# A change to a kernel

A Trainium2 kernel in Tile for eight cores. Each change is traced through the code before it is run; then its result is given, and at the end why.

## The inputs

From the reference program:

~~~python
kernel_name = 'mk_adj_resnorm_d2_adj_r2_8fed75'
_drawn_inputs = setup_float32
def setup_float32(seed: int=0):
    np.random.seed(seed)
    _w = jnp.asarray
    def _rec_inputs():
        import jax
        import jax.numpy as jnp
        _gk = jax.random.key(0)
        x = -0.0005207 + 1.001 * jax.random.normal(jax.random.fold_in(_gk, 1), (8192, 128), jnp.float32)
        _a = jax.random.bernoulli(jax.random.fold_in(_gk, 2), 0.000976562, (8192, 8192))
        _a = jnp.logical_or(_a, jnp.eye(8192, dtype=bool))
        _af = _a.astype(jnp.float32)
        _af = _af * jax.random.uniform(jax.random.fold_in(_gk, 3), (8192, 8192), jnp.float32, 0.05, 1)
        adj = _af
        return (x, adj)
    x, adj = _rec_inputs()
    def _L0_gnn_setup():
        import jax, jax.numpy as jnp
        import numpy as np
        IN_DIM = 128
        OUT_DIM = 128
        N = 8192
        key = jax.random.key(0)
        k_x, k_adj, k_w, k_b = jax.random.split(key, 4)
        x = jax.random.normal(k_x, (N, IN_DIM), dtype=jnp.float32)
        adj = jax.random.uniform(k_adj, (N, N), dtype=jnp.float32)
        bound = 1.0 / np.sqrt(2 * IN_DIM)
        W = jax.random.uniform(k_w, (OUT_DIM, 2 * IN_DIM), dtype=jnp.float32, minval=-bound, maxval=bound)
        b = jax.random.uniform(k_b, (OUT_DIM,), dtype=jnp.float32, minval=-bound, maxval=bound)
        return {'x': x, 'adj': adj, 'W': W, 'b': b}
    _L0_gnn_all = _L0_gnn_setup()
    _L0_gnn_in = {k: v for k, v in _L0_gnn_all.items() if k in ('W', 'b')}
    del _L0_gnn_all
    def _L1_gnn_setup():
        import jax, jax.numpy as jnp
        import numpy as np
        ALPHA = 0.1
        N, F = (8192, 128)
        key = jax.random.key(0)
        k1, k2, k3 = jax.random.split(key, 3)
        x = jax.random.normal(k1, (N, F), dtype=jnp.float32)
        adj = jax.random.uniform(k2, (N, N), dtype=jnp.float32)
        h = jax.random.normal(k3, (N, F), dtype=jnp.float32)
        return {'x': x, 'adj': adj, 'h': h}
    _L1_gnn_all = _L1_gnn_setup()
    _L1_gnn_in = {k: v for k, v in _L1_gnn_all.items() if k in ('h',)}
    del _L1_gnn_all
    return {'x': x, 'adj': adj, 'L0_gnn_W': _L0_gnn_in['W'], 'L0_gnn_b': _L0_gnn_in['b'], 'L1_gnn_h': _L1_gnn_in['h']}
def setup_float32(seed=0):
    import zlib
    import numpy as np
    out = dict(_drawn_inputs(seed))
    spreads = {}
    factors = {}
    for name, (base, spread) in spreads.items():
        noise = np.random.default_rng([zlib.crc32(name.encode()), seed]).standard_normal(out[name].shape)
        drawn = base * np.exp(spread * noise) if base else spread * noise
        out[name] = jnp.asarray(drawn.astype(out[name].dtype))
    for name, factor in factors.items():
        out[name] = (out[name] * factor).astype(out[name].dtype)
    return out
def setup_inputs():
    return {k: jnp.asarray(v).astype(jnp.bfloat16) for k, v in setup_float32(0).items()}
~~~

## The kernel

This version passes the check below.

~~~python
from collections import deque
from concourse import bass, mybir
from concourse.masks import make_identity
FP = mybir.dt.float32
BF = mybir.dt.bfloat16
ALU = mybir.AluOpType
ACT = mybir.ActivationFunctionType
ENG = mybir.EngineType
GROUPS = [list(range(8))]
EPS = 1e-5
NQ = 8
FG = ((0, 1), (2, 3), (4, 5), (6,), (7,))
BANK = ((0, 0), (0, 1), (1, 0), (1, 1), (2, 0), (2, 1), (1, 2), (3, 0))
FGOF = {q: g for g, qs in enumerate(FG) for q in qs}
HN = 6
PREFETCH = 3
MM = 0.066
X1_WAIT, X1_LAST = 6.6, 3.8
def pace():
    t, ts = 3.5, []
    for n in range(4 * NQ):
        if n:
            t += 3.2 if n < 4 else 1.55
            if n > 4 and n % 4 == 1:
                t += 1.1 if n == 9 else 0.95
            if n == 28:
                t += 0.8
        ts.append(t)
    return ts
def input_shard_spec():
    return {
        "adj": (("core_a", "core_b"), None),
        "L1_gnn_h": (("core_a", "core_b"), None),
    }
def place(b, k):
    return 6 * b + k if k < 6 else 2 * k + b
def kernel(tc, ins, outs):
    nc = tc.nc
    x, adj, W, b, h = (ins[k] for k in ("x", "adj", "L0_gnn_W", "L0_gnn_b", "L1_gnn_h"))
    out = outs[0]
    pid = nc.sync.partition_id()
    blk = pid // 2
    half = pid % 2
    apid = nc.scalar.partition_id()
    with (
        tc.sbuf_pool(name="const", bufs=1) as cpool,
        tc.sbuf_pool(name="wk", bufs=2) as wk,
        tc.psum_pool(name="pacc", bufs=1) as pacc,
        tc.manual_schedule(engines={ENG.PE, ENG.DVE, ENG.Activation, ENG.SP, ENG.Pool}),
    ):
        idb = cpool.tile([128, 128], BF, name="idb")
        make_identity(nc, idb[:])
        ones = cpool.tile([1, 128], BF, name="ones")
        nc.gpsimd.memset(ones[:], 1.0)
        mhalf = cpool.tile([128, 2], FP, name="mhalf")
        nc.gpsimd.memset(mhalf[:], -0.5)
        epst = cpool.tile([128, 1], FP, name="epst")
        nc.gpsimd.memset(epst[:], EPS)
        eps2 = cpool.tile([128, 1], FP, name="eps2")
        nc.gpsimd.memset(eps2[:], EPS / 0.81)
        seven = cpool.tile([128, 8], FP, name="seven")
        nc.gpsimd.memset(seven[:], 1.0)
        warm = cpool.tile([128, 1], FP, name="warm")
        nc.scalar.activation(warm[:], seven[:, bass.ds(apid, 1)], ACT.Abs_reciprocal_sqrt, bias=epst[:])
        wsb = cpool.tile([128, 256], BF, name="wsb")
        bsb = cpool.tile([1, 128], BF, name="bsb")
        xown = cpool.tile([128, 8, 128], BF, name="xown")
        wT = cpool.tile([128, 2, 128], BF, name="wT")
        xT = cpool.tile([128, 8, 128], BF, name="xT", tag="xT")
        adjT = [cpool.tile([128, 32, 128], FP, name=f"adjT{q}") for q in range(NQ)]
        x1all = [cpool.tile([128, 8, 128], BF, name=f"x1all{q}") for q in range(NQ)]
        x1t = cpool.tile([128, 8, 128], FP, name="x1t")
        adjv = adj[:, :].rearrange("(p s) (a g m) -> s a g p m", p=128, a=4, g=4)
        xv = x[:, :].rearrange("(a p k) d -> a p k d", a=4, k=16)
        hv = h[:, :].rearrange("(p s) d -> p s d", s=16)
        def ln_stats(y, n):
            st = wk.tile([128, n, 6], FP, name=f"st{n}")
            mv = wk.tile([128, n, 2], FP, name=f"mv{n}")
            for k in range(n):
                nc.vector.bn_stats(st[:, k, :], y[:, k, :])
            for k in range(n):
                nc.vector.bn_aggr(mv[:, k, :], st[:, k, :])
            return mv
        def ln_norm_pool(y, mv, dst, n):
            rs = wk.tile([128, n, 1], FP, name=f"rs{n}")
            nc.gpsimd.tensor_scalar(rs[:], mv[:, :, 1:2], EPS, None, ALU.add)
            nc.gpsimd.tensor_tensor(rs[:], rs[:], mhalf[:, 0:n].unsqueeze(2), ALU.pow)
            for k in range(n):
                nc.gpsimd.tensor_scalar(dst[:, k, :], y[:, k, :], mv[:, k, 0:1], rs[:, k, :], ALU.subtract, ALU.mult)
        def ln_norm(y, mv, dst, n, eps=None):
            rs = wk.tile([128, n, 1], FP, name=f"rs{n}")
            nc.scalar.activation(rs[:], mv[:, :, 1:2], ACT.Abs_reciprocal_sqrt, bias=(eps or epst)[:])
            for k in range(n):
                nc.vector.tensor_scalar(dst[:, k, :], y[:, k, :], mv[:, k, 0:1], rs[:, k, :], ALU.subtract, ALU.mult)
        acc = [pacc.tile([128, 4, 128], FP, name=f"acc{i}") for i in range(4)]
        def blockT(q, a, kk):
            return adjT[q][:, a * 8 + kk // 2, :].bitcast(BF).rearrange("p (i e) -> p e i", e=2)[:, kk % 2, :]
        scr = acc[3][:, 0, :]
        wps = [pacc.tile([128, 4, 128], FP, name=f"wp{i}") for i in range(2)]
        todo = sorted(((rc, kc, a) for rc in range(NQ) for kc in range(NQ) for a in range(4)),
                      key=lambda u: (FGOF[u[0]], u[1], u[0], u[2]))
        started, laid, avail = set(), set(), {}
        clk = {"pe": 0.0}
        def l1_mm(rc, kc, a):
            bank, i = BANK[rc]
            for r in (2 * a, 2 * a + 1):
                nc.tensor.matmul(acc[bank][:, i, :], lhsT=blockT(rc, a, place(r % 2, kc)),
                                 rhs=x1all[kc][:, r, :], start=bank not in started and rc != 7,
                                 stop=(kc == NQ - 1 and r == 7), skip_group_check=True)
                started.add(bank)
            clk["pe"] += 2 * MM
        def l1_until(t, most=1000):
            while clk["pe"] < t and most:
                most -= 1
                u = next((u for u in todo if (u[0], u[2]) in laid and clk["pe"] >= avail.get(u[1], 1e9)), None)
                if u is None:
                    nxt = min((v for v in avail.values() if v > clk["pe"]), default=t)
                    clk["pe"] = min(t, nxt)
                else:
                    todo.remove(u)
                    l1_mm(*u)
        st8 = {}
        def send(cc, i, dst, mine):
            inc = cc.remote_dma_broadcast_einops(dst, mine, remote_sem=cc.sems[i], repeat="R p f -> S p R f")
            cc.wait_inc(cc.sems[i], inc, acquire=[dst])
        def epi_a(q):
            y = wk.tile([128, 1, 128], FP, name="y1")
            nc.vector.scalar_tensor_tensor(y[:, 0, :], wps[q // 4][:, q % 4, :], 0.0, xown[:, q, :], ALU.max, ALU.add)
            st8["ln"] = (y, ln_stats(y, 1))
        def epi_b(q):
            x1 = wk.tile([128, 1, 128], BF, name="x1")
            (ln_norm if q == NQ - 1 else ln_norm_pool)(*st8["ln"], x1, 1)
            send(st8["cc"], q, x1all[q][:], x1[:, 0, :])
            if q < HN:
                nc.gpsimd.tensor_copy(x1t[:, q, :], x1[:, 0, :])
            else:
                nc.gpsimd.tensor_add(x1t[:, q, :], x1t[:, q, :], x1[:, 0, :])
        ov = out[:, :].rearrange("(a p s) d -> p a (s d)", a=4, s=16)
        ogs = [cpool.tile([128, 8, len(qs), 128], BF, name=f"og{g}") for g, qs in enumerate(FG)]
        def leave(g, o):
            n, k0 = len(FG[g]), FG[g][0]
            og = ogs[g]
            send(st8["cc"], NQ + g, og[:].rearrange("p r k d -> p r (k d)"), o[:].rearrange("p k d -> p (k d)"))
            if n == 1:
                s = place(0, k0)
                nc.sync.dma_start(out=ov[:, :, s * 128:(s + 2) * 128], in_=og[:].rearrange("p (a b) k d -> p a (b k d)", b=2))
                return
            for bb in range(2):
                s = place(bb, k0)
                nc.sync.dma_start(out=ov[:, :, s * 128:(s + n) * 128],
                                  in_=og[:].rearrange("p (a b) k d -> b p a (k d)", b=2)[bb])
        with (
            tc.sbuf_pool(name="xp", bufs=1) as xpool,
            tc.sbuf_pool(name="nat", bufs=4) as npool,
            tc.collective(replica_groups=GROUPS, shared_outs=[t[:] for t in (*x1all, *ogs)], sems=NQ + len(FG)) as cc,
        ):
            st8["cc"] = cc
            nats = deque()
            def load_x(a):
                nc.sync.dma_start(out=xall[:, a].rearrange("p k d -> p (k d)"),
                                  in_=xv[a].rearrange("p k d -> p (k d)"))
            def load(n):
                if n >= 4 * NQ:
                    return
                q, a = n // 4, n % 4
                if n < 4:
                    load_x(n)
                nt = npool.tile([128, 4, 512], BF, name="nat")
                nc.sync.dma_start(
                    out=nt[:],
                    in_=adjv[bass.ds(place(half, q), 1), a].rearrange("b g (c v) m -> (b g) c v m", v=4))
                nats.append(nt)
                if n == 2:
                    nc.sync.dma_start(out=wsb[:], in_=W[:, :])
                    nc.sync.dma_start(out=bsb[:], in_=b[:].unsqueeze(0))
                if n == 27:
                    hsb = st8["hsb"] = cpool.tile([128, 8, 128], BF, name="hsb", tag="xT")
                    nc.sync.dma_start(out=hsb[:, 0:6, :], in_=hv[:, bass.ds(place(half, 0), 6), :])
                    nc.sync.dma_start(out=hsb[:, 6:8, :],
                                      in_=hv.rearrange("p (k b) d -> b p k d", b=2)[bass.ds(half, 1), :, 6:8, :]
                                      .rearrange("b p k d -> (b p) k d"))
            xall = xpool.tile([128, 4, 16, 128], BF, name="xall")
            for n in range(PREFETCH):
                load(n)
            ts = pace()
            def dummy(k):
                for _ in range(k):
                    nc.tensor.matmul(scr, lhsT=idb[:], rhs=idb[:], start=True, stop=True)
            later = {}
            for n in range(4 * NQ):
                q, a = n // 4, n % 4
                if a == 0:
                    hps = pacc.tile([128, 128], FP, name="hps", tag="hps", bufs=2)
                load(n + PREFETCH)
                nt = nats.popleft()
                for i in range(0, 8, 4):
                    nc.vector.transpose(
                        adjT[q][:, a * 8 + i:a * 8 + i + 4, :].rearrange("p s (t v) -> p v s t", v=4),
                        nt[:].bitcast(FP).rearrange("p v (t s) -> p v s t", s=8)[:, :, i:i + 4])
                l1_until(ts[n])
                if n == 3:
                    for gg in range(2):
                        px = acc[gg][:].rearrange("p k d -> p (k d)").bitcast(BF).rearrange("p (k d) -> p k d", k=8)
                        for k in range(4):
                            nc.tensor.transpose(px[:, k, :], xown[:, gg * 4 + k, :], idb[:])
                        nc.scalar.copy(xT[:, gg * 4:(gg + 1) * 4, :], px[:, 0:4, :])
                if n < 4:
                    dummy((60, 14, 14, 6)[n])
                for kk in range(16):
                    nc.tensor.matmul(hps[:], lhsT=xall[:, a, kk, :], rhs=blockT(q, a, kk),
                                     start=(a == 0 and kk == 0), stop=(a == 3 and kk == 15))
                clk["pe"] = max(clk["pe"], ts[n]) + 16 * MM
                laid.add((q, a))
                if n == 2:
                    xf = xall[:].rearrange("p a s d -> p (a s) d")
                    row0 = apid // 2 * 16
                    nc.scalar.copy(xown[:, 0:6, :], xf[:, bass.ds(row0 + place(apid % 2, 0), 6), :])
                    for k in (6, 7):
                        nc.scalar.copy(xown[:, k, :], xf[:, bass.ds(row0 + place(apid % 2, k), 1), :].rearrange("p s d -> p (s d)"))
                    pw = acc[2][:].rearrange("p k d -> p (k d)").bitcast(BF).rearrange("p (k d) -> p k d", k=8)
                    for k in range(2):
                        nc.tensor.transpose(pw[:, k, :], wsb[:, k * 128:(k + 1) * 128], idb[:])
                    nc.scalar.copy(wT[:], pw[:, 0:2, :])
                if n == 29:
                    hsb = st8["hsb"]
                    nc.vector.scalar_tensor_tensor(x1t[:, 0:HN, :], hsb[:, 0:HN, :], 0.1, x1t[:, 0:HN, :],
                                                   ALU.mult, ALU.add)
                    nc.scalar.mul(x1t[:, HN:, :], hsb[:, HN:, :], 0.1)
                for act in later.pop(n, ()):
                    act()
                ks = {3: (0,), 4: (1, 2, 3), 9: (4, 5, 6, 7)}.get(n, ())
                for k in ks:
                    nc.tensor.matmul(wps[k // 4][:, k % 4, :], lhsT=ones[:], rhs=bsb[:], start=k % 4 == 0, stop=False,
                                     skip_group_check=True)
                for k in ks:
                    nc.tensor.matmul(wps[k // 4][:, k % 4, :], lhsT=xT[:, k, :], rhs=wT[:, 0, :], start=False,
                                     stop=False, skip_group_check=True)
                if a == 3:
                    hT = wk.tile([128, 128], BF, name="hT")
                    nc.scalar.copy(hT[:], hps[:])
                    l1_until(clk["pe"] + 0.55)
                    nc.tensor.matmul(wps[q // 4][:, q % 4, :], lhsT=hT[:], rhs=wT[:, 1, :],
                                     start=False, stop=True, skip_group_check=True)
                    clk["pe"] += 0.1
                    avail[q] = clk["pe"] + (X1_WAIT - 0.3 * (q == 0) if q < NQ - 1 else X1_LAST)
                    later[n + 1] = [lambda q=q: epi_a(q)]
                    later[n + 2] = [lambda q=q: epi_b(q)]
            for n in sorted(later):
                for act in later[n]:
                    act()
            l1_until(avail[NQ - 1])
            nc.scalar.mul(acc[3][:, 0, :], x1t[:, 7, :], 1 / 0.9)
            for g, qs in enumerate(FG):
                n, k0 = len(qs), qs[0]
                for u in [u for u in todo if u[0] in qs]:
                    l1_mm(*u)
                if g == len(FG) - 1:
                    y = acc[3][:, 0:1, :]
                    mv = ln_stats(y, 1)
                    o = wk.tile([128, 1, 128], BF, name="o1")
                    ln_norm(y, mv, o, 1, eps2)
                    leave(g, o)
                    continue
                y = wk.tile([128, n, 128], FP, name=f"y{n}")
                nc.vector.scalar_tensor_tensor(y[:], acc[BANK[k0][0]][:, BANK[k0][1]:BANK[k0][1] + n, :], 0.9, x1t[:, k0:k0 + n, :],
                                               ALU.mult, ALU.add)
                mv = ln_stats(y, n)
                o = wk.tile([128, n, 128], BF, name=f"o{n}")
                ln_norm(y, mv, o, n)
                leave(g, o)
~~~

## The check

Each version is built for the chip and then run in the instruction-level simulator with its race detector on. The run must end, and the outputs must be finite and agree with the reference within bounds. A version can fail by a data race, a semaphore race, a deadlock, NaN or inf, wrong values, a read of memory that it has not written, or a refusal by the build. The simulator fills memory that was never written with NaN and refuses most reads of bytes that still belong to an earlier tile. Tile gives a tile its slot at its first write; tiles of one tag take their slots in the order in which the code first writes them, while other ready work may be reordered; a deadlock over slots is found when the kernel is built.

## Change 1, to the kernel above

~~~diff
--- before.py
+++ after.py
@@ -52,8 +52,6 @@
         make_identity(nc, idb[:])
         ones = cpool.tile([1, 128], BF, name="ones")
         nc.gpsimd.memset(ones[:], 1.0)
-        mhalf = cpool.tile([128, 2], FP, name="mhalf")
-        nc.gpsimd.memset(mhalf[:], -0.5)
         epst = cpool.tile([128, 1], FP, name="epst")
         nc.gpsimd.memset(epst[:], EPS)
         eps2 = cpool.tile([128, 1], FP, name="eps2")
@@ -83,8 +81,7 @@
             return mv
         def ln_norm_pool(y, mv, dst, n):
             rs = wk.tile([128, n, 1], FP, name=f"rs{n}")
-            nc.gpsimd.tensor_scalar(rs[:], mv[:, :, 1:2], EPS, None, ALU.add)
-            nc.gpsimd.tensor_tensor(rs[:], rs[:], mhalf[:, 0:n].unsqueeze(2), ALU.pow)
+            nc.scalar.activation(rs[:], mv[:, :, 1:2], ACT.Abs_reciprocal_sqrt, bias=epst[:])
             for k in range(n):
                 nc.gpsimd.tensor_scalar(dst[:, k, :], y[:, k, :], mv[:, k, 0:1], rs[:, k, :], ALU.subtract, ALU.mult)
         def ln_norm(y, mv, dst, n, eps=None):
@@ -95,7 +92,6 @@
         acc = [pacc.tile([128, 4, 128], FP, name=f"acc{i}") for i in range(4)]
         def blockT(q, a, kk):
             return adjT[q][:, a * 8 + kk // 2, :].bitcast(BF).rearrange("p (i e) -> p e i", e=2)[:, kk % 2, :]
-        scr = acc[3][:, 0, :]
         wps = [pacc.tile([128, 4, 128], FP, name=f"wp{i}") for i in range(2)]
         todo = sorted(((rc, kc, a) for rc in range(NQ) for kc in range(NQ) for a in range(4)),
                       key=lambda u: (FGOF[u[0]], u[1], u[0], u[2]))
@@ -129,7 +125,7 @@
             st8["ln"] = (y, ln_stats(y, 1))
         def epi_b(q):
             x1 = wk.tile([128, 1, 128], BF, name="x1")
-            (ln_norm if q == NQ - 1 else ln_norm_pool)(*st8["ln"], x1, 1)
+            ln_norm(*st8["ln"], x1, 1)
             send(st8["cc"], q, x1all[q][:], x1[:, 0, :])
             if q < HN:
                 nc.gpsimd.tensor_copy(x1t[:, q, :], x1[:, 0, :])
@@ -183,10 +179,7 @@
             for n in range(PREFETCH):
                 load(n)
             ts = pace()
-            def dummy(k):
-                for _ in range(k):
-                    nc.tensor.matmul(scr, lhsT=idb[:], rhs=idb[:], start=True, stop=True)
-            later = {}
+            later, soon = {}, {}
             for n in range(4 * NQ):
                 q, a = n // 4, n % 4
                 if a == 0:
@@ -194,6 +187,9 @@
                 load(n + PREFETCH)
                 nt = nats.popleft()
                 for i in range(0, 8, 4):
+                    if i:
+                        for act in soon.pop(n, ()):
+                            act()
                     nc.vector.transpose(
                         adjT[q][:, a * 8 + i:a * 8 + i + 4, :].rearrange("p s (t v) -> p v s t", v=4),
                         nt[:].bitcast(FP).rearrange("p v (t s) -> p v s t", s=8)[:, :, i:i + 4])
@@ -204,8 +200,6 @@
                         for k in range(4):
                             nc.tensor.transpose(px[:, k, :], xown[:, gg * 4 + k, :], idb[:])
                         nc.scalar.copy(xT[:, gg * 4:(gg + 1) * 4, :], px[:, 0:4, :])
-                if n < 4:
-                    dummy((60, 14, 14, 6)[n])
                 for kk in range(16):
                     nc.tensor.matmul(hps[:], lhsT=xall[:, a, kk, :], rhs=blockT(q, a, kk),
                                      start=(a == 0 and kk == 0), stop=(a == 3 and kk == 15))
@@ -244,9 +238,9 @@
                     clk["pe"] += 0.1
                     avail[q] = clk["pe"] + (X1_WAIT - 0.3 * (q == 0) if q < NQ - 1 else X1_LAST)
                     later[n + 1] = [lambda q=q: epi_a(q)]
-                    later[n + 2] = [lambda q=q: epi_b(q)]
-            for n in sorted(later):
-                for act in later[n]:
+                    soon[n + 2] = [lambda q=q: epi_b(q)]
+            for acts in (later, soon):
+                for act in sum(acts.values(), []):
                     act()
             l1_until(avail[NQ - 1])
             nc.scalar.mul(acc[3][:, 0, :], x1t[:, 7, :], 1 / 0.9)
~~~

### Trace

1. The hunks, in order.
 - `mhalf` and its memset go (Pool, SBUF `const`).
 - `ln_norm_pool` takes its `rs` from ScalarE instead of two Pool operations.
 - `scr = acc[3][:, 0, :]` goes (PSUM, the tile of BANK entry (3,0)).
 - `epi_b` calls `ln_norm` for every q.
 - `dummy` goes, and a second dict `soon` appears.
 - `soon.pop(n)` runs between the two transposes of trip n.
 - The call `dummy((60, 14, 14, 6)[n])` goes.
 - `epi_b` is registered in `soon[n + 2]`, and the tail drains `later` and then `soon`.

2. Are any removed names still used? `mhalf` was read only in `ln_norm_pool`, and that line is gone. `scr` was read only in `dummy`, also gone. `ln_norm_pool` stays defined without a caller. No dangling name remains.

3. Are the operands of the new normalisation legal? `ln_norm` reads `mv[:, :, 1:2]`, shape [128,1,1], on ScalarE with an SBUF bias `epst` of [128,1]. It then runs a VectorE `tensor_scalar` from fp32 `y` to bf16 `x1`, both in SBUF. `epst` is memset before any trip. q = 7 already used this path with n = 1. The tag `rs1` keeps its shape and is written and read inside one `epi_b` call. This closes.

4. Does `st8["ln"]` still hold the right q? For q = 0, a == 3 occurs at n = 3. `later[4]` runs `epi_a(0)` in the body of trip 4, and `soon[5]` runs `epi_b(0)` in trip 5 before its second transpose. The next `epi_a` is at n = 8. For q = 3 (n = 15) the trips are 16 and 17. For q = 7 (n = 31) the keys are 32 and 33, both beyond the loop. `for acts in (later, soon)` runs `epi_a(7)` and then `epi_b(7)`. `later` holds only key 32 by then, so the pairing is intact.

5. Is the guard `if i:` entered once? `range(0, 8, 4)` gives i = 0 and 4, so the pop happens once per trip, at i = 4. Sends still go q = 0..7 and then the output groups, on semaphores 0..7 and 8..12. No semaphore index changes.

6. Which other statements of a trip did `epi_b` move past? Formerly `epi_b(q)` ran from `later.pop(n)`, which stands after the `if n == 29:` block. Now it runs near the top of the trip, ahead of `l1_until(ts[n])`, the 16 `hps` matmuls and that block. The question is whether any q has n + 2 = 29. For q = 6, a == 3 at n = 4·6 + 3 = 27, so the key is exactly 29.

7. What does `epi_b(6)` touch? With HN = 6, q = 6 takes the else branch: `nc.gpsimd.tensor_add(x1t[:, q, :], x1t[:, q, :], x1[:, 0, :])`. It reads `x1t[:, 6, :]`. Besides that add, the writers of `x1t` are these:
 - `tensor_copy(x1t[:, q, :], ...)` for q = 0..5, slices 0 to 5 only.
 - At n == 29, the `scalar_tensor_tensor` on `x1t[:, 0:HN, :]`, slices 0 to 5.
 - At n == 29, `nc.scalar.mul(x1t[:, HN:, :], hsb[:, HN:, :], 0.1)`, slices 6 and 7, the first write of them apart from the add's own.
 The mul is now written after the add that consumes it.

8. Could the scheduler put the mul first? The context is `manual_schedule` over all five engines, and dependencies follow the order of the code: the add reads and writes slice 6, then the mul overwrites it. The mul must therefore wait for the add. No schedule gives the add the value 0.1·h. `x1t` is a `const` tile with its own name and bufs=1, so slice 6 has no earlier writer under that tile: 128 partitions × 128 fp32, never written.

9. What follows numerically if the read were let through? The add would store NaN in slice 6, and the mul would then replace it with 0.1·h. Slice 6 would lack `x1`, so the output for k = 6 would be finite but without its residual. The unwritten read comes earlier than that.

10. Does q = 7 suffer likewise? `epi_b(7)` runs after the loop, so slice 7 has the mul's 0.1·h by then. The slices below 6 were all copied by trip 25 (q = 5 has n = 23), ahead of the in-place update at 29. Only slice 6 is hit.

11. What did the removed dummies give the PE? They were `start=True, stop=True` matmuls on `acc[3][:, 0, :]`, leaving its written bits set. `l1_mm` never starts bank 3: `start=bank not in started and rc != 7`. The seed comes from `nc.scalar.mul(acc[3][:, 0, :], x1t[:, 7, :], 1 / 0.9)`. The Trainium skill's PSUM page says that ScalarE writes leave the bits alone and that a matmul without the first flag adds where the bit is set and overwrites where it is clear. With the dummies gone no earlier TensorE write reaches this tile, because the `px` transposes use `acc[0]` and `acc[1]` and `pw` uses `acc[2]`.

12. Does an rc = 7 unit run before the seed? `todo` sorts it last. From avail[0] ≈ 21.1 to the laying of (7, 0) after ts[28] ≈ 58.5, spare PE time holds about 120 units, against 168 ready ones for rc < 7 and kc < 6. The backlog lasts up to the seed, so none runs early. Slice (3,0) then depends on the bits' initial state: set keeps the seed, clear loses it. The printed lines do not fix that state, so this is a possible second fault, met later.

13. Weighing. The read of `x1t[:, 6, :]` in trip 29 is certain on every schedule and precedes the bank 3 accumulation. The value left afterwards would also be wrong, but the first event is a Pool read of bytes that nothing has written. The forecast is a failure by reading unwritten memory.

Verdict before the run: it reads memory that it has not written, or goes out of bounds (chance of passing: 3 in 100).

### Result

The version read memory that it had not written, or went out of bounds.

~~~text
concourse.bass_interp.WorkerFailure: Worker process crashed during simulation: 1 (exit code 1), 2 (exit code 1), 3 (exit code 1), 4 (exit code 1), 5 (exit code 1), 6 (exit code 1), 7 (exit code 1), 8 (exit code 1)
Worker 1 raised RuntimeError: Attempt to read data for sbuf tensor x1t_145 (id: 33) accessed memory that's uninitialized
(The other workers' errors are in this exception's `raised`, and on stderr.)
~~~

## Trying a fix

Step 7 found it: worker 1's unwritten `x1t_145` (id 33) is `x1t`, slice 6, which `epi_b(6)` adds to before the block at 29 seeds it. Block 28 is after `hsb` (trip 24) and slice 5 (trip 25). Step 11's bank 3 bits need one starting matmul again.

~~~diff
--- before.py
+++ after.py
@@ -180,4 +180,5 @@
                 load(n)
             ts = pace()
+            nc.tensor.matmul(acc[3][:, 0, :], lhsT=idb[:], rhs=idb[:], start=True, stop=True)
             later, soon = {}, {}
             for n in range(4 * NQ):
@@ -216,5 +217,5 @@
                         nc.tensor.transpose(pw[:, k, :], wsb[:, k * 128:(k + 1) * 128], idb[:])
                     nc.scalar.copy(wT[:], pw[:, 0:2, :])
-                if n == 29:
+                if n == 28:
                     hsb = st8["hsb"]
                     nc.vector.scalar_tensor_tensor(x1t[:, 0:HN, :], hsb[:, 0:HN, :], 0.1, x1t[:, 0:HN, :],
~~~

At trip 28 the mul writes slices 6 and 7 before `epi_b(6)` adds in trip 29, and slices 0 to 5 already hold their copies. One identity matmul sets the bits of `acc[3][:, 0, :]`, so the seed is accumulated onto; it adds no tile. The remaining risk is a wait cycle from the earlier block or from ScalarE in `epi_b`, but each wait points to code written earlier, so a pass is likely. Chance of passing: 90 in 100.

The patched version passed the check.

The pass confirms that seeding slice 6 a trip earlier cures the read of unwritten bytes; the patched version was not run on a chip. The added matmul had no run alone, so the need for it is not proven. The patch keeps `soon`; it gives up one trip of slack for the `hsb` loads and brings back one of the removed matmuls. Moving only the `nc.scalar.mul` line to trip 28 would also seed slice 6.

## Why change 1 failed

Tile takes dependencies from written order, so a read placed ahead of a slice's first write finds nothing of its tile there, however the engines run. Before the change the same trip ran the one-off block first and then `later.pop(n)`, which kept the first write of the slice ahead of its reader.

A chip would be harmed: the mul overwrites the add's result, and slice 6 keeps 0.1·h without its `x1` term. That chip outcome was not run.

The trace in hindsight. The forecast was right. Steps 6 to 8 decided it, and they hold.

Step 12's "about 120 units" of spare PE time, against 168 ready ones, is an estimate that was not summed trip by trip. Its closing doubt, whether the bits of bank 3 are set when the `acc[3]` seed is added to, is not settled by either run: the failing version stopped on `x1t`, and the patched version sets those bits with its matmul on `acc[3][:, 0, :]` with `start=True`.

To carry over. When a deferred callback is moved to an earlier point of a loop trip, find the trip where it coincides with a one-off block such as `if n == 29:`, and check that every slice it reads is still written first.
